# A change to a kernel

A Trainium2 kernel in raw Bass. Each change is traced through the code before it is run; then its result is given, and at the end why.

## The inputs

From the reference program:

~~~python
kernel_name = 'mk_cond_seq_d2_seqx_r2_79ede9'
~~~

The reference program's inputs, by name, type and shape:

~~~text
x: float32 [64, 128, 512]
cond_2048: float32 [64, 1024]
mask_BxSx1_fk1: float32 [64, 128, 1]
mask_BxS_ff1: float32 [64, 128]
L0_cond_ln_w: float32 [512]
L0_cond_ln_b: float32 [512]
L0_cond_Wq: float32 [512, 512]
L0_cond_bq: float32 [512]
L0_cond_Wk: float32 [512, 512]
L0_cond_bk: float32 [512]
L0_cond_Wv: float32 [512, 512]
L0_cond_bv: float32 [512]
L0_cond_W_emb: float32 [1024, 1024]
L0_cond_b_emb: float32 [1024]
L0_cond_ln2_w: float32 [512]
L0_cond_ln2_b: float32 [512]
L0_cond_W_out: float32 [512, 512]
L0_cond_b_out: float32 [512]
L1_cond_norm_w: float32 [512]
L1_cond_norm_b: float32 [512]
L1_cond_q_w: float32 [512, 512]
L1_cond_q_b: float32 [512]
L1_cond_k_w: float32 [512, 512]
L1_cond_k_b: float32 [512]
L1_cond_v_w: float32 [512, 512]
L1_cond_v_b: float32 [512]
L1_cond_emb_w: float32 [1024, 1024]
L1_cond_emb_b: float32 [1024]
L1_cond_sb_norm_w: float32 [512]
L1_cond_sb_norm_b: float32 [512]
L1_cond_out_w: float32 [512, 512]
L1_cond_out_b: float32 [512]
~~~

## The kernel

This version passes the check below. Parts that the changes do not touch are left out, as marked.

~~~python
from contextlib import ExitStack
from itertools import islice, zip_longest
import concourse.bass as bass
from concourse import mybir
F32 = mybir.dt.float32
F32R = mybir.dt.float32r
ALU = mybir.AluOpType
ACT = mybir.ActivationFunctionType
AX_X = mybir.AxisListType.X
P = 128
PAIR = 2
RING = 3
BIG = -1000000.0
EPS = 1e-5
def load_rows(sp, x, xr, pair, slot, arrived):
    sp.dma_start(xr[:, slot], x[bass.ds(pair * PAIR, PAIR)].rearrange("b t d -> t b d")).then_inc(arrived, 16)
def seq(per, pair, k):
    return pair * per + k
def f32(ap):
    return ap.bitcast(F32)
def build(nc, T, out):
    x_d, cond_d = T["x"], T["cond_2048"]
    B, S, D = x_d.shape
    TE = cond_d.shape[1]
    NP = B // PAIR
    C = D // P
# ... lines 27 to 29 left out
    KE = TE // P
    assert S == P and D1 == 32 and D0 == 64 and NP > 4
    x1_d = nc.dram_tensor("x_between_layers", [B, S, D], F32).ap()
    mask_d = nc.dram_tensor("mask_parts", [2, 2, B, S], F32).ap()
    root = ExitStack()
    with root:
        def sem(name):
            return root.enter_context(nc.semaphore(name))
        def sb(ctx, name, shape, dt=F32):
            return ctx.enter_context(nc.sbuf_tensor(name, shape, dt))
        ps = [root.enter_context(nc.psum_tensor(f"bank{i}", [P, 512], F32)) for i in range(8)]
        w_hi = sb(root, "w_hi", [P, 4, C, D], F32R)
        w_lo = sb(root, "w_lo", [P, 4, C, D], F32R)
        ident = sb(root, "ident", [P, P])
        ones = sb(root, "ones", [1, P])
        bias_all = sb(root, "bias_all", [P, 3, D])
        half_gain = sb(root, "half_gain", [P, 2, C, B])
        half_shift = sb(root, "half_shift", [P, 2, C, B])
        vec = sb(root, "vec", [P, 64])
        mask_col = sb(root, "mask_col", [P, 2, B])
        mask_off = sb(root, "mask_off", [P, B])
# ... lines 51 to 56 stand in the diff
        at = 0
        for name in ("L0_cond_ln_w", "L0_cond_ln_b", "L0_cond_ln2_w", "L0_cond_ln2_b", "L0_cond_b_emb",
                     "L1_cond_norm_w", "L1_cond_norm_b", "L1_cond_sb_norm_w", "L1_cond_sb_norm_b",
# ... lines 60 to 63 left out
        n_vec = at
        def vcol(name, c):
            r = vec_rows[name][0] + c
            return vec[:, r:r + 1]
        mats = [[("L0_cond_Wq", "L0_cond_bq"), ("L0_cond_Wk", "L0_cond_bk"), ("L0_cond_Wv", "L0_cond_bv"),
                 ("L0_cond_W_out", "L0_cond_b_out")],
                [("L1_cond_q_w", "L1_cond_q_b"), ("L1_cond_k_w", "L1_cond_k_b"), ("L1_cond_v_w", "L1_cond_v_b"),
# ... lines 71 to 92 stand in the diff
    for c in range(C):
        last = nc.scalar.activation(w_hi[:, n, c, :], raw[n][:, c, :], ACT.Copy, scale=gain(c))
    return last
def low_part_of(nc, w_hi, w_lo, raw, n, C, gain):
    if gain is None:
        return nc.vector.tensor_tensor(w_lo[:, n], raw[n][:], f32(w_hi[:, n]), ALU.subtract)
    for c in range(C):
        last = nc.vector.scalar_tensor_tensor(w_lo[:, n, c, :], raw[n][:, c, :], gain(c), f32(w_hi[:, n, c, :]),
# ... lines 101 to 108 stand in the diff
        mask_in = sb(ctx, "mask_in", [B, 2, P])
        mask_top = sb(ctx, "mask_top", [B, 2])
        mask_hi = sb(ctx, "mask_hi", [B, 2, P], F32R)
# ... lines 112 to 130 stand in the diff
        vec_ps, vec_ready = sem("vec_ps"), sem("vec_ready")
        mask_ps, mask_step, mask_out = sem("mask_ps"), sem("mask_step"), sem("mask_out")
        mask_off_ready = sem("mask_off_ready")
        tanh_ready, cond_step = sem("tanh_ready"), sem("cond_step")
# ... lines 135 to 143 stand in the diff
            return None if n == 3 else lambda c: vcol("L0_cond_ln_w", c)
        loads = [(cond[:], T["cond_2048"]),
                 (mask_in[:, 0, :], T["mask_BxSx1_fk1"].rearrange("b s o -> b (s o)")),
                 (mask_in[:, 1, :], T["mask_BxS_ff1"])]
        loads2 = []
        for name, (r, n) in vec_rows.items():
            if r < 2 * C:
                loads.append((vec_in[r:r + n, :], T[name].rearrange("(c p) -> c p", p=P)))
            else:
                loads2.append((vec_in2[r - 2 * C:r - 2 * C + n, :], T[name].rearrange("(c p) -> c p", p=P)))
        block = ctx.enter_context(nc.Block())
        @block.sync
# ... lines 156 to 176 stand in the diff
            sp.wait_ge(mask_out, 32)
        @block.gpsimd
        def _(pool):
            nc.gpsimd.memset(ident[:], 0.0).then_inc(zeroed, 1)
# ... lines 181 to 184 left out
            nc.gpsimd.memset(neg_half[:], -0.5)
            nc.gpsimd.memset(ones[:], 1.0).then_inc(consts_ready, 1)
            nc.gpsimd.memset(f32(key_bias[:]), 0.0).then_inc(cleared, 1)
# ... lines 188 to 193 stand in the diff
            nc.scalar.activation(cond_tanh[:], cond[:], ACT.Tanh, scale=0.5).then_inc(tanh_ready, 1)
            act.wait_ge(vec_ps, 1)
            nc.scalar.activation(vec[:, 0:2 * C], ps[0][:, 0:2 * C], ACT.Copy).then_inc(vec_ready, 1)
            act.wait_ge(mask_ps, 1)
            nc.scalar.activation(mask_col[:], ps[1][:, 0:2 * B].rearrange("p (l b) -> p l b", l=2), ACT.Copy)
            act.wait_ge(cond_ps, 1)
# ... lines 200 to 208 stand in the diff
            nc.scalar.activation(vec[:, 2 * C:n_vec], ps[0][:, 2 * C:n_vec], ACT.Copy).then_inc(vec_ready, 1)
# ... lines 210 to 213 left out
        def _(dve):
# ... lines 215 to 225 left out
            for n in range(2):
                last = nc.vector.tensor_scalar(mask_in[:, n, :], mask_in[:, n, :], mask_top[:, n:n + 1], None,
                                               ALU.subtract)
            last.then_inc(mask_step, 1)
            dve.wait_ge(mask_step, 4)
# ... lines 231 to 274 stand in the diff
            pe.wait_ge(small_in, 16 * len(loads))
            nc.tensor.transpose(ps[0][:, 0:2 * C], vec_in[:], ident[0:2 * C, 0:2 * C]).then_inc(vec_ps, 1)
            for n in range(2):
                last = nc.tensor.transpose(ps[1][:, n * B:(n + 1) * B], mask_in[:, n, :], ident[0:B, 0:B])
            last.then_inc(mask_ps, 1)
            pe.wait_ge(cond_step, 1)
            for k in range(KE):
                last = nc.tensor.transpose(ps[2][:, k * B:(k + 1) * B], cond_tanh[:, k * P:(k + 1) * P],
# ... lines 283 to 291 stand in the diff
                                            start=(c == 0), stop=(c == C - 1))
                last.then_inc(bias_ps, 1)
# ... lines 294 to 321 stand in the diff
                nc.tensor.matmul(ps[BIAS_BANKS[k]][:, :], ones[:], bias_in[:, n, :], start=True,
                                 stop=True).then_inc(bias_all_ps, 1)
def second_weights(nc, mats, T, sem, sb, ps, w_hi, w_lo, raw, raw_in, ones, bias_all, qk_bias, vec, vec_rows, vcol,
                   x1_d, xr, x_in, bias_ps, rows_stored, B, D, C):
    with ExitStack() as ctx:
        bias_in = sb(ctx, "bias_in1", [1, 2, D])
        bias_loaded = sem("bias_loaded1")
        bias_step, split = sem("bias_step1"), sem("split1")
# ... lines 330 to 391 left out
    last = None
    for last in steps:
# ... lines 394 to 398 left out
def woven(one, other, n=None):
    for _ in islice(zip_longest(one, other), n):
        pass
def bodies(eng, NP, body):
    body(0, True, True, False)
    with eng.Fori(1, NP - 2) as i:
# ... lines 405 to 411 stand in the diff
    BQ, BV, BO = range(3)
    HB = 2
# ... lines 414 to 422 stand in the diff
    q_exp = sb(ctx, "q_exp", [P, PAIR, D])
    qT = sb(ctx, "qT", [P, PAIR, C, P])
    k_rows = sb(ctx, "k_rows", [P, PAIR, C, P])
    v = sb(ctx, "v", [P, PAIR, H, DV])
    k_sum = sb(ctx, "k_sum", [P, PAIR, C])
    q_sum = sb(ctx, "q_sum", [P, PAIR, H])
    att = sb(ctx, "att", [P, PAIR, C, DY])
# ... lines 430 to 432 left out
    hs = sb(ctx, "hs", [P, PAIR, C, P])
# ... lines 434 to 457 stand in the diff
        sp.wait_ge(s["rows_preset"], 1)
        def load_masks(pair, slot):
            for n, r in enumerate((64, 96)):
                sp.dma_start(f32(mask_rows[r:r + 1, slot, :]),
                             mask_d[0, n, bass.ds(pair * PAIR, PAIR)].rearrange("b t -> (b t)").unsqueeze(0))\
# ... lines 463 to 470 stand in the diff
                sp.dma_start(x1_d[prev * PAIR + b], x1[:, b]).then_inc(stored, 16)
        def body(i, first, more, last):
            if not first:
                store(i - 1)
                sp.wait_ge(stored, seq(16 * PAIR, i - 1, 16 * PAIR))
            if more:
                sp.wait_ge(x_in, seq(16, i, 32))
# ... lines 478 to 483 stand in the diff
    def _(pool):
        nc.gpsimd.memset(f32(mask_rows[:]), 1.0).then_inc(s["rows_preset"], 1)
        def inverse_root(n, var, e, to, var_eps_sem, rstd_sem, pair):
            nc.gpsimd.tensor_tensor(e[:], var[:, :, 1], eps[:], ALU.add).then_inc(var_eps_sem, 1)
            pool.wait_ge(var_eps_sem, seq(1, pair, 1))
            nc.gpsimd.tensor_tensor(to[:], e[:], neg_half[:], ALU.pow).then_inc(rstd_sem, 1)
# ... lines 490 to 495 stand in the diff
            pool.wait_ge(s["var"], seq(1, pair, 1))
            inverse_root(1, mv, ve, rstd, s["var_eps"], s["rstd"], pair)
# ... lines 498 to 502 left out
        def biases(pair, slot, first):
# ... lines 504 to 509 left out
            nc.gpsimd.tensor_copy(mask_now[:], mask_col[:, 0, bass.ds(pair * PAIR, PAIR)]).then_inc(s["masks"], 1)
            pool.wait_ge(s["masks"], seq(1, pair, 1))
            for b in range(PAIR):
# ... lines 513 to 519 stand in the diff
                end(i - 1)
# ... lines 521 to 530 left out
    def _(dve):
        nc.vector.memset(v[:], 1.0)
        nc.vector.memset(att[:], 0.0).then_inc(s["preset"], 1)
        dve.wait_ge(s["preset"], 1)
# ... lines 535 to 541 stand in the diff
            nc.vector.tensor_copy(seen[:], eps[:, 0:1])
            for b in range(PAIR):
                last = nc.vector.bn_aggr(mv[:, b], stats[:, b])
            last.then_inc(s["var"], 1)
        def norm(pair, slot):
            dve.wait_ge(s["rstd"], seq(1, pair, 1))
            for b in range(PAIR):
                nc.vector.tensor_scalar(xn[:, b], xr[:, slot, b], mv[:, b, 0:1], rstd[:, b:b + 1], ALU.subtract,
                                        ALU.mult).then_inc(s["xn"], 1)
        def x_low(pair, banks):
            for b in range(PAIR):
                dve.wait_ge(s["xT_hi"], seq(PAIR, pair, b + 1))
                nc.vector.tensor_tensor(xT_lo[:, :, b, :], banks[b][:, :].rearrange("p (c t) -> p c t", c=C),
                                        f32(xT_hi[:, :, b, :]), ALU.subtract).then_inc(s["xT_lo"], 1)
# ... lines 556 to 570 left out
            nc.vector.tensor_tensor(x1[:, b], ps[b][:, :], xr[:, slot, b], ALU.add).then_inc(s["x1"], 1)
# ... lines 572 to 607 left out
        def outputs(i):
            for b in range(PAIR):
# ... lines 610 to 627 left out
                nc.vector.bn_stats(stats_y[:, b], z[:, b]).then_inc(s["y_stats"], 1)
            dve.wait_ge(s["y_stats"], seq(PAIR, i, PAIR))
            nc.vector.tensor_copy(seen[:], eps[:, 0:1])
# ... lines 631 to 639 stand in the diff
            key_maxima(i)
# ... lines 641 to 646 left out
            if not last:
                norm(i + 1, (i + 1) % RING)
            values(i, 0)
# ... lines 650 to 661 stand in the diff
        end_norm(NP - 1)
# ... lines 663 to 666 left out
    def _(act):
        def x_high(pair, banks):
            for b in range(PAIR):
                act.wait_ge(s["xT_ps"], seq(PAIR, pair, b + 1))
                nc.scalar.activation(xT_hi[:, :, b, :], banks[b][:, :].rearrange("p (c t) -> p c t", c=C),
                                     ACT.Copy).then_inc(s["xT_hi"], 1)
# ... lines 673 to 696 left out
        def h_high(prev):
            for b in range(PAIR):
                act.wait_ge(s["silu"], seq(PAIR, prev, b + 1))
                nc.scalar.activation(h_hi[:, :, b, :], hs[:, b], ACT.Copy).then_inc(s["h_hi"], 1)
        def query_T(i):
            for b in range(PAIR):
                act.wait_ge(s["q_tr"], seq(PAIR, i, b + 1))
# ... lines 704 to 710 stand in the diff
            if not first:
# ... lines 712 to 724 left out
    def _(pe):
        pe.wait_ge(s["preset"], 2)
        def x_transposed(pair):
            for b in range(PAIR):
                pe.wait_ge(s["xn"], seq(PAIR, pair, b + 1))
                for c in range(C):
                    last = nc.tensor.transpose(ps[2 + b][:, c * P:(c + 1) * P], xn[:, b, c * P:(c + 1) * P], ident[:])
                last.then_inc(s["xT_ps"], 1)
# ... lines 733 to 744 left out
        def weights_turned(i, b):
            pe.wait_ge(s["q_exp"], seq(PAIR, i, b + 1))
            pe.wait_ge(s["v"], seq(PAIR, i, PAIR))
            for c in range(C):
                done = nc.tensor.transpose(ps[(6, 4)[b]][:, c * P:(c + 1) * P], q_exp[:, b, c * P:(c + 1) * P],
                                           ident[:])
            done.then_inc(s["q_tr"], 1)
# ... lines 752 to 758 stand in the diff
                dst = ps[f // 2][:, (f % 2) * PAIR * P:(f % 2 + 1) * PAIR * P]
                nc.tensor.matmul(dst, key_bias[:, f * P:(f + 1) * P], mask_rows[:, i % RING, :],
# ... lines 761 to 763 left out
                done = run(project_features(nc, w_hi, w_lo, K, f, xT_hi, xT_lo, dst, C, False))
# ... lines 765 to 770 left out
            for b in range(PAIR):
                run(project_rows(nc, w_hi, w_lo, V, xT_hi, xT_lo, b, ps[4 + b], C)).then_inc(s["v_ps"], 1)
            pe.wait_ge(s["k_exp"], seq(2, i, 2))
# ... lines 774 to 780 stand in the diff
            outputs1 = () if first else out_rows(i - 1, 1)
            run(islice(outputs1, 7))
            for b in range(PAIR):
# ... lines 784 to 787 left out
                for c in range(C):
                    for r in range(2):
                        rows = slice(DH * r, DH * r + DH)
                        done = nc.tensor.matmul(ps[A_BANKS[b]][rows, c * DV:(c + 1) * DV], k_rows[:, b, c, rows],
                                                v[:, b, 2 * c + r, :], start=True, stop=True,
# ... lines 793 to 798 stand in the diff
                for c in range(C):
# ... lines 800 to 806 stand in the diff
            for f in range(C):
# ... lines 808 to 813 left out
        z_transposed(NP - 1)
# ... lines 815 to 821 stand in the diff
    HB = 512 // P
    HY = H // 2
    xn = sb(ctx, "xn1", [P, PAIR, D])
    xT_hi = sb(ctx, "xT_hi1", [P, C, PAIR, P], F32R)
    xT_lo = sb(ctx, "xT_lo1", [P, C, PAIR, P], F32R)
# ... lines 827 to 841 left out
    h_hi = sb(ctx, "h_hi1", [P, C, PAIR, P], F32R)
    h_lo = sb(ctx, "h_lo1", [P, C, PAIR, P], F32R)
    y_out = sb(ctx, "y_out", [P, PAIR, D])
    stats = sb(ctx, "stats1", [P, PAIR, 6])
    stats_y = sb(ctx, "stats_y1", [P, PAIR, 6])
    mv = sb(ctx, "mv1", [P, PAIR, 2])
    mv_y = sb(ctx, "mv_y1", [P, PAIR, 2])
    ve = sb(ctx, "ve1", [P, PAIR])
    ve_y = sb(ctx, "ve_y1", [P, PAIR])
    rstd = sb(ctx, "rstd1", [P, PAIR])
    rstd_y = sb(ctx, "rstd_y1", [P, PAIR])
    gains = sb(ctx, "gains1", [P, 2, C, PAIR])
    mask_now = sb(ctx, "mask_now1", [P, PAIR])
    v_bias = sb(ctx, "v_bias1", [P, PAIR, D])
    seen = sb(ctx, "seen1", [P, 1])
    s = {n: sem("l1_" + n) for n in (
# ... lines 858 to 863 stand in the diff
    V_BANKS = (4, 6)
# ... lines 865 to 867 left out
    O_BANKS = (5, 4)
    X_BANKS = (7, 6)
    T_BANKS = (7, 0)
    block = ctx.enter_context(nc.Block())
    @block.sync
    def _(sp):
        def load_masks(pair):
            for a in range(HC):
                sp.dma_start(f32(mask_rows[DH * a:DH * a + 2, :]),
                             mask_d[1, :, bass.ds(pair * PAIR, PAIR)].rearrange("r b t -> r (b t)"))\
                    .then_inc(s["masks_in"], 16)
        def store(prev, b):
# ... lines 880 to 885 stand in the diff
                store(i - 1, 1)
                sp.wait_ge(s["stored"], seq(16 * PAIR, i - 1, 16 * PAIR))
# ... lines 888 to 899 left out
    def _(pool):
        def end_rstd(prev, b):
            pool.wait_ge(s["y_var"], seq(PAIR, prev, b + 1))
            nc.gpsimd.tensor_tensor(ve_y[:, b:b + 1], mv_y[:, b, 1:2], eps[:, 0:1], ALU.add).then_inc(s["y_var_eps"], 1)
            pool.wait_ge(s["y_var_eps"], seq(PAIR, prev, b + 1))
# ... lines 905 to 910 stand in the diff
            pool.wait_ge(s["var"], seq(1, pair, 1))
            nc.gpsimd.tensor_tensor(ve[:], mv[:, :, 1], eps[:], ALU.add).then_inc(s["var_eps"], 1)
            pool.wait_ge(s["var_eps"], seq(1, pair, 1))
            nc.gpsimd.tensor_tensor(rstd[:], ve[:], neg_half[:], ALU.pow).then_inc(s["rstd"], 1)
# ... lines 915 to 923 left out
            nc.gpsimd.tensor_copy(mask_now[:], mask_col[:, 1, bass.ds(pair * PAIR, PAIR)]).then_inc(s["masks"], 1)
# ... lines 925 to 949 left out
    def _(dve):
        def row_stats(pair, slot):
            dve.wait_ge(x_in, seq(16, pair, 16) if not isinstance(pair, int) or pair > 0 else 32)
            for b in range(PAIR):
                nc.vector.bn_stats(stats[:, b], xr[:, slot, b]).then_inc(s["stats"], 1)
            dve.wait_ge(s["stats"], seq(PAIR, pair, PAIR))
            nc.vector.tensor_copy(seen[:], eps[:, 0:1])
            for b in range(PAIR):
                last = nc.vector.bn_aggr(mv[:, b], stats[:, b])
            last.then_inc(s["var"], 1)
        def norm(pair, slot):
            dve.wait_ge(s["rstd"], seq(1, pair, 1))
            for b in range(PAIR):
                nc.vector.tensor_scalar(xn[:, b], xr[:, slot, b], mv[:, b, 0:1], rstd[:, b:b + 1], ALU.subtract,
                                        ALU.mult).then_inc(s["xn"], 1)
        def x_low(pair, b):
            dve.wait_ge(s["xT_hi"], seq(PAIR, pair, b + 1))
            nc.vector.tensor_tensor(xT_lo[:, :, b, :], ps[X_BANKS[b]][:, :].rearrange("p (c t) -> p c t", c=C),
                                    f32(xT_hi[:, :, b, :]), ALU.subtract).then_inc(s["xT_lo"], 1)
# ... lines 969 to 1016 left out
            nc.vector.scalar_tensor_tensor(hs[:, b], th[:, b], 1.0, g[:, b], ALU.add, ALU.mult).then_inc(s["silu"], 1)
# ... lines 1018 to 1039 left out
        def body(i, first, more, last):
# ... lines 1041 to 1057 left out
            maxima(i, 0, (2, 3))
            if not first:
# ... lines 1060 to 1073 stand in the diff
            end_outputs(NP - 1, b)
            end_norm(NP - 1, b)
# ... lines 1076 to 1083 left out
        def x_high(pair, b):
            act.wait_ge(s["xT_ps"], seq(PAIR, pair, b + 1))
            nc.scalar.activation(xT_hi[:, :, b, :], ps[X_BANKS[b]][:, :].rearrange("p (c t) -> p c t", c=C),
                                 ACT.Copy).then_inc(s["xT_hi"], 1)
# ... lines 1088 to 1168 left out
    def _(pe):
        def x_transposed(pair, b):
            pe.wait_ge(s["xn"], seq(PAIR, pair, b + 1))
            for c in range(C):
                last = nc.tensor.transpose(ps[X_BANKS[b]][:, c * P:(c + 1) * P], xn[:, b, c * P:(c + 1) * P], ident[:])
            last.then_inc(s["xT_ps"], 1)
# ... lines 1175 to 1235 left out
        def turned(prev, b):
            for q in range(C + 1):
                if q == 0 or q == C:
                    pe.wait_ge(s["yT"], seq(2 * PAIR, prev, 2 * b + (1 if q == 0 else 2)))
                dst = ps[Y_BANKS[b][0]][:, q * P:(q + 1) * P] if q < C else ps[Y_BANKS[b][1]][:, 0:P]
                last = nc.tensor.transpose(dst, prob[:, b, q, :], ident[:])
                if q == C:
                    last.then_inc(s["y_ps"], 1)
                yield
# ... lines 1245 to 1263 left out
        def body(i, first, more, last):
# ... lines 1265 to 1289 left out
            if first:
                pe.wait_ge(s["preset"], 2)
            pe.wait_ge(s["v"], seq(PAIR, i, 1))
            if not first:
# ... lines 1294 to 1300 stand in the diff
                x_transposed(i + 1, 1)
# ... lines 1302 to 1304 left out
            if not last:
# ... lines 1306 to 1311 stand in the diff
            weight_scores(NP - 1, b)
# ... lines 1313 to 1341 left out
~~~

## The check

Each version is built for the chip and then run in the instruction-level simulator with its race detector on. The run must end, and the outputs must be finite and agree with the reference within bounds. A version can fail by a data race, a semaphore race, a deadlock, NaN or inf, wrong values, a read of memory that it has not written, or a refusal by the build. The simulator fills memory that was never written with NaN and refuses most reads of bytes that still belong to an earlier tile.

## Change 1, to the kernel above

~~~diff
--- before.py
+++ after.py
@@ -51,6 +51,7 @@
         qk_bias = sb(root, "qk_bias", [P, 2, C])
         xr = sb(root, "xr", [P, RING, PAIR, D])
         x_in = [sem("l0_x_in"), sem("l1_x_in")]
+        cond_T = sb(root, "cond_T", [P, KE, B])
         eps = sb(root, "eps", [P, 2])
         neg_half = sb(root, "neg_half", [P, 2])
         vec_rows = {}
@@ -71,22 +72,98 @@
                  ("L1_cond_out_w", "L1_cond_out_b")]]
         raw1_in = [sem(f"raw1_in{n}") for n in range(4)]
         bias1_ps, stored0 = sem("bias1_ps"), sem("l0_stored")
+        e = [{n: sem(f"l{l}_emb_{n}") for n in ("in0", "in1", "in2", "in3", "ps", "rows", "T_ps", "scale", "shift",
+                                                 "done")} for l in range(2)]
+        emb_w = (T["L0_cond_W_emb"], T["L1_cond_emb_w"])
+        emb_v = (("L0_cond_b_emb", "L0_cond_ln2_w", "L0_cond_ln2_b"),
+                 ("L1_cond_emb_b", "L1_cond_sb_norm_w", "L1_cond_sb_norm_b"))
+        emb = [Embedding(nc, e[l], emb_w[l], cond_T, half_gain[:, l], half_shift[:, l], ident,
+                         [[vcol(n, c) for c in range(T[n].shape[0] // P)] for n in emb_v[l]], B, D, C, KE)
+               for l in range(2)]
         with ExitStack() as both:
             raw1 = [sb(both, f"raw1_{n}", [P, C, D]) for n in range(4)]
             with ExitStack() as ctx:
                 key_bias = sb(ctx, "key_bias", [P, D], F32R)
+                xn = sb(ctx, "xn", [P, PAIR, D])
+                xT_hi = sb(ctx, "xT_hi", [P, C, PAIR, P], F32R)
+                xT_lo = sb(ctx, "xT_lo", [P, C, PAIR, P], F32R)
+                stats = sb(ctx, "stats", [P, PAIR, 6])
+                mv = sb(ctx, "mv", [P, PAIR, 2])
+                ve = sb(ctx, "ve", [P, PAIR])
+                rstd = sb(ctx, "rstd", [P, PAIR])
+                seen = sb(ctx, "seen", [P, 1])
+                x_tiles = (xn, xT_hi, xT_lo, stats, mv, ve, rstd, seen)
+                s = {n: sem("l0_" + n) for n in (
+                    "preset", "rows_preset", "masks_in", "masks", "v_bias", "x_biased", "stats", "var", "var_eps",
+                    "rstd", "xn", "xT_ps", "xT_hi", "xT_lo", "kT_ps", "k_neg", "k_exp", "q_ps", "q", "q_max", "q_less",
+                    "q_exp", "v_ps", "v", "q_tr", "k_tr", "qT", "k_rows", "att_ps", "k_sum", "att", "y_ps", "q_sum",
+                    "y", "y_stats", "y_var", "y_var_eps", "y_rstd", "z", "z_ps", "gains", "g", "tanh", "silu", "h_hi",
+                    "h_lo", "o_ps", "x1")}
                 setup(nc, mats[0], T, sem, sb, ps, ident, ones, w_hi, w_lo, bias_all, key_bias, half_gain,
                       half_shift, vec, vec_rows, n_vec, vcol, mask_col, mask_off, mask_d, eps, neg_half, x_d, xr,
-                      x_in[0], raw1, B, D, C, KE)
-                layer0(nc, ctx, sem, sb, ps, x_d, x1_d, xr, x_in[0], w_hi, w_lo, ident, bias_all, key_bias,
+                      x_in[0], emb[0], raw1, cond_T, x_tiles, s, B, D, C, KE)
+                layer0(nc, ctx, s, x_tiles, emb[0], sem, sb, ps, x_d, x1_d, xr, x_in[0], w_hi, w_lo, ident, bias_all, key_bias,
                        half_gain, half_shift, mask_col, mask_d, eps, neg_half,
                        [T[w] for w, _ in mats[1]], raw1, raw1_in, bias1_ps,
                        [vcol("L1_cond_norm_b", c) for c in range(C)], stored0, B, NP, D, C, H0, D0)
             second_weights(nc, mats[1], T, sem, sb, ps, w_hi, w_lo, raw1, raw1_in, ones, bias_all, qk_bias, vec,
                            vec_rows, vcol, x1_d, xr, x_in[1], bias1_ps, stored0, B, D, C)
         with ExitStack() as ctx:
-            layer1(nc, ctx, sem, sb, ps, x1_d, out, xr, x_in[1], w_hi, w_lo, ident, bias_all, qk_bias,
+            layer1(nc, ctx, emb[1], sem, sb, ps, x1_d, out, xr, x_in[1], w_hi, w_lo, ident, bias_all, qk_bias,
                    half_gain, half_shift, mask_col, mask_off, mask_d, eps, neg_half, B, NP, D, C, HC, H1, D1)
+class Embedding:
+    PARTS = 4
+    def __init__(self, nc, s, w, cond_T, half_gain, half_shift, ident, columns, B, D, C, KE):
+        self.nc, self.s, self.w, self.cond_T = nc, s, w, cond_T
+        self.half_gain, self.half_shift, self.ident = half_gain, half_shift, ident
+        self.bias, self.norm_gain, self.norm_shift = columns
+        self.B, self.D, self.C, self.KE = B, D, C, KE
+        self.wide = 2 * D // self.PARTS
+    def room(self, parts, rows, one_scale, shift):
+        self.parts = [r[:].rearrange("p c d -> p (c d)").rearrange("p (k f) -> p k f", k=self.KE) for r in parts]
+        self.rows, self.one_scale, self.shift = rows, one_scale, shift
+    def load(self, sp, parts):
+        for q, part in enumerate(parts):
+            view = part[:].rearrange("p c d -> p (c d)").rearrange("p (k f) -> p k f", k=self.KE)
+            sp.dma_start(view, self.w[:, q * self.wide:(q + 1) * self.wide].rearrange("(k p) n -> p k n", p=P))\
+                .then_inc(self.s[f"in{q}"], 16)
+    def products(self, pe, bank):
+        for q in range(0, self.PARTS, 2):
+            for t in range(2):
+                pe.wait_ge(self.s[f"in{q + t}"], 16)
+            at = q // 2 * self.wide
+            for k in range(self.KE):
+                for t in range(2):
+                    last = self.nc.tensor.matmul(bank[self.B * t:self.B * t + self.B, at:at + self.wide],
+                                                 self.cond_T[:, k, :], self.parts[q + t][:, k, :], start=(k == 0),
+                                                 stop=(k == self.KE - 1), tile_position=(0, self.B * t))
+        last.then_inc(self.s["ps"], 1)
+    def copy_rows(self, dve, bank):
+        dve.wait_ge(self.s["ps"], 1)
+        self.nc.vector.tensor_copy(self.rows[:], bank[:, :]).then_inc(self.s["rows"], 1)
+    def turned(self, pe, bank):
+        pe.wait_ge(self.s["rows"], 1)
+        for c in range(self.C):
+            last = self.nc.tensor.transpose(bank[:, c * P:(c + 1) * P], self.rows[:, c * P:(c + 1) * P], self.ident[:])
+        last.then_inc(self.s["T_ps"], 1)
+    def gains(self, dve, bank):
+        nc, B, C = self.nc, self.B, self.C
+        dve.wait_ge(self.s["T_ps"], 1)
+        for c in range(C):
+            at = (c % 2) * P + (c // 2) * B
+            nc.vector.tensor_scalar(self.one_scale[:, c, :], bank[:, at:at + B], self.bias[c], 1.0, ALU.add, ALU.add)
+            last = nc.vector.tensor_scalar(self.shift[:, c, :], bank[:, self.wide + at:self.wide + at + B],
+                                           self.bias[C + c], None, ALU.add)
+        last.then_inc(self.s["scale"], 1)
+        dve.wait_ge(self.s["scale"], 1)
+        for c in range(C):
+            nc.vector.tensor_scalar(self.half_gain[:, c, :], self.one_scale[:, c, :], self.norm_gain[c], 0.5,
+                                    ALU.mult, ALU.mult)
+            last = nc.vector.scalar_tensor_tensor(self.shift[:, c, :], self.one_scale[:, c, :], self.norm_shift[c],
+                                                  self.shift[:, c, :], ALU.mult, ALU.add)
+        last.then_inc(self.s["shift"], 1)
+        dve.wait_ge(self.s["shift"], 1)
+        nc.vector.tensor_scalar(self.half_shift, self.shift[:], 0.5, None, ALU.mult).then_inc(self.s["done"], 1)
 def high_part(nc, w_hi, raw, n, C, gain):
     if gain is None:
         return nc.scalar.activation(w_hi[:, n], raw[n][:], ACT.Copy)
@@ -101,8 +178,8 @@
                                               ALU.mult, ALU.subtract)
     return last
 def setup(nc, mats, T, sem, sb, ps, ident, ones, w_hi, w_lo, bias_all, key_bias, half_gain, half_shift,
-          vec, vec_rows, n_vec, vcol, mask_col, mask_off, mask_d, eps, neg_half, x_d, xr, x_in, emb_room, B, D, C,
-          KE):
+          vec, vec_rows, n_vec, vcol, mask_col, mask_off, mask_d, eps, neg_half, x_d, xr, x_in, emb, emb_room,
+          cond_T, x_tiles, s, B, D, C, KE):
     with ExitStack() as ctx:
         vec_in = sb(ctx, "vec_in", [2 * C, P])
         vec_in2 = sb(ctx, "vec_in2", [n_vec - 2 * C, P])
@@ -112,19 +189,12 @@
         mask_lo = sb(ctx, "mask_lo", [B, 2, P], F32R)
         cond = sb(ctx, "cond", [B, KE * P])
         cond_tanh = sb(ctx, "cond_tanh", [B, KE * P])
-        cond_T = sb(ctx, "cond_T", [P, KE, B])
         raw = [sb(ctx, f"raw0_{n}", [P, C, D]) for n in range(4)]
         bias_in = sb(ctx, "bias_in0", [1, 4, D])
-        EMB_RING, EMB_PARTS = 4, 8
-        DE = 2 * 2 * D // EMB_PARTS
-        w_emb = [r[:].rearrange("p c d -> p (c d)").rearrange("p (k f) -> p k f", k=KE) for r in emb_room]
-        emb_rows = sb(ctx, "emb_rows", [P, D])
-        one_scale = sb(ctx, "one_scale", [P, 2, C, B])
-        shift = sb(ctx, "shift", [P, 2, C, B])
+        xn, xT_hi, xT_lo, stats, mv, ve, rstd, seen = x_tiles
         small_in, small_in2 = sem("small_in"), sem("small_in2")
         bias_loaded = sem("bias_loaded0")
         raw_in = [sem(f"raw_in0_{n}") for n in range(4)]
-        emb_in = [sem(f"emb_in{q}") for q in range(EMB_PARTS)]
         zeroed, cleared = sem("zeroed"), sem("cleared0")
         ident_ready = sem("ident_ready")
         consts_ready = sem("consts_ready")
@@ -135,9 +205,8 @@
         cond_ps, cond_ready = sem("cond_ps"), sem("cond_ready")
         bias_ps, bias_step, split = sem("bias_ps0"), sem("bias_step0"), sem("split0")
         bias_all_ps = sem("bias_all_ps0")
-        emb_ps, emb_copied = sem("emb_ps"), sem("emb_copied")
-        emb_T_ps, emb_step = sem("emb_T_ps"), sem("emb_step")
-        EMB_BANKS, EMB_T_BANKS = (4, 5), (2, 1)
+        X_BANKS = (4, 2)
+        WEIGHTS = (1, 0, 2, 3)
         BIAS_BANKS = (3, 6, 7)
         off = vec_rows["L0_cond_ln_b"][0]
         def gain(n):
@@ -156,21 +225,16 @@
         def _(sp):
             for dst, src in loads:
                 sp.dma_start(dst, src).then_inc(small_in, 16)
-            for n, (w, b) in enumerate(mats):
-                sp.dma_start(raw[n][:], T[w].rearrange("(c p) n -> p c n", p=P)).then_inc(raw_in[n], 16)
+            load_rows(sp, x_d, xr, 0, 0, x_in)
+            for n in WEIGHTS:
+                sp.dma_start(raw[n][:], T[mats[n][0]].rearrange("(c p) n -> p c n", p=P)).then_inc(raw_in[n], 16)
             for n, (w, b) in enumerate(mats):
                 sp.dma_start(bias_in[:, n, :], T[b].rearrange("(o d) -> o d", o=1)).then_inc(bias_loaded, 16)
             for dst, src in loads2:
                 sp.dma_start(dst, src).then_inc(small_in2, 16)
-            for q in range(EMB_PARTS):
-                name = ("L0_cond_W_emb", "L1_cond_emb_w")[q // 4]
-                if q >= EMB_RING:
-                    sp.wait_ge(emb_ps, (q - EMB_RING) // 2 + 1)
-                sp.dma_start(w_emb[q % EMB_RING],
-                             T[name][:, (q % 4) * DE:(q % 4 + 1) * DE].rearrange("(k p) n -> p k n", p=P))\
-                    .then_inc(emb_in[q], 16)
-            for pair in range(2):
-                load_rows(sp, x_d, xr, pair, pair, x_in)
+            sp.wait_ge(x_in, 16)
+            load_rows(sp, x_d, xr, 1, 1, x_in)
+            emb.load(sp, emb_room)
             sp.wait_ge(mask_step, 6)
             for n, part in enumerate((mask_hi, mask_lo)):
                 sp.dma_start(mask_d[:, n].rearrange("l b t -> b l t"), f32(part[:])).then_inc(mask_out, 16)
@@ -188,6 +252,11 @@
             pool.wait_ge(cleared, 1)
             nc.gpsimd.memset(f32(key_bias[64:65, :]), 1.0)
             nc.gpsimd.memset(f32(key_bias[96:97, :]), 1.0).then_inc(cleared, 1)
+            pool.wait_ge(cleared, 2)
+            pool.wait_ge(s["var"], 1)
+            nc.gpsimd.tensor_tensor(ve[:], mv[:, :, 1], eps[:], ALU.add).then_inc(s["var_eps"], 1)
+            pool.wait_ge(s["var_eps"], 1)
+            nc.gpsimd.tensor_tensor(rstd[:], ve[:], neg_half[:], ALU.pow).then_inc(s["rstd"], 1)
         @block.scalar
         def _(act):
             act.wait_ge(small_in, 16 * len(loads))
@@ -200,9 +269,13 @@
             nc.scalar.activation(cond_T[:], ps[2][:, 0:KE * B].rearrange("p (k b) -> p k b", k=KE),
                                  ACT.Copy, scale=0.5).then_inc(cond_ready, 1)
             act.wait_ge(mask_ps, 2)
-            nc.scalar.activation(mask_off[:], ps[EMB_BANKS[1]][:, 0:B], ACT.Copy).then_inc(mask_off_ready, 1)
+            nc.scalar.activation(mask_off[:], ps[5][:, 0:B], ACT.Copy).then_inc(mask_off_ready, 1)
+            for b in range(PAIR):
+                act.wait_ge(s["xT_ps"], b + 1)
+                nc.scalar.activation(xT_hi[:, :, b, :], ps[X_BANKS[b]][:, :].rearrange("p (c t) -> p c t", c=C),
+                                     ACT.Copy).then_inc(s["xT_hi"], 1)
             act.wait_ge(vec_ready, 1)
-            for n in range(4):
+            for n in WEIGHTS:
                 act.wait_ge(raw_in[n], 16)
                 high_part(nc, w_hi, raw, n, C, gain(n)).then_inc(split, 1)
             act.wait_ge(vec_ps, 2)
@@ -231,44 +304,37 @@
             nc.vector.tensor_copy(mask_hi[:], mask_in[:]).then_inc(mask_step, 1)
             dve.wait_ge(mask_step, 5)
             nc.vector.tensor_tensor(mask_lo[:], mask_in[:], f32(mask_hi[:]), ALU.subtract).then_inc(mask_step, 1)
+            dve.wait_ge(x_in, 16)
+            for b in range(PAIR):
+                nc.vector.bn_stats(stats[:, b], xr[:, 0, b]).then_inc(s["stats"], 1)
+            dve.wait_ge(s["stats"], PAIR)
+            dve.wait_ge(consts_ready, 1)
+            nc.vector.tensor_copy(seen[:], eps[:, 0:1])
+            for b in range(PAIR):
+                last = nc.vector.bn_aggr(mv[:, b], stats[:, b])
+            last.then_inc(s["var"], 1)
+            dve.wait_ge(s["rstd"], 1)
+            for b in range(PAIR):
+                nc.vector.tensor_scalar(xn[:, b], xr[:, 0, b], mv[:, b, 0:1], rstd[:, b:b + 1], ALU.subtract,
+                                        ALU.mult).then_inc(s["xn"], 1)
+            for b in range(PAIR):
+                dve.wait_ge(s["xT_hi"], b + 1)
+                nc.vector.tensor_tensor(xT_lo[:, :, b, :], ps[X_BANKS[b]][:, :].rearrange("p (c t) -> p c t", c=C),
+                                        f32(xT_hi[:, :, b, :]), ALU.subtract).then_inc(s["xT_lo"], 1)
             dve.wait_ge(vec_ready, 1)
-            for n in range(4):
-                dve.wait_ge(split, n + 1)
+            for k, n in enumerate(WEIGHTS):
+                dve.wait_ge(split, k + 1)
                 low_part_of(nc, w_hi, w_lo, raw, n, C, gain(n))
             dve.wait_ge(bias_loaded, 64)
             dve.wait_ge(cleared, 2)
             for n in range(3):
-                dve.wait_ge(bias_ps, n + 1)
+                dve.wait_ge(bias_ps, WEIGHTS.index(n) + 1)
                 last = nc.vector.tensor_tensor(bias_in[:, n, :], ps[BIAS_BANKS[n]][0:1, :], bias_in[:, n, :], ALU.add)
             last.then_inc(bias_step, 1)
             dve.wait_ge(bias_step, 1)
             nc.vector.tensor_copy(key_bias[0:1, :], bias_in[:, 1, :]).then_inc(bias_step, 1)
             dve.wait_ge(bias_step, 2)
             nc.vector.tensor_tensor(key_bias[32:33, :], bias_in[:, 1, :], f32(key_bias[0:1, :]), ALU.subtract)
-            for n, pre in enumerate((("L0_cond_b_emb", "L0_cond_ln2_w", "L0_cond_ln2_b"),
-                                     ("L1_cond_emb_b", "L1_cond_sb_norm_w", "L1_cond_sb_norm_b"))):
-                be, gw, gb = pre
-                dve.wait_ge(emb_ps, 2 * (n + 1))
-                nc.vector.tensor_copy(emb_rows[:], ps[EMB_BANKS[n]][:, :]).then_inc(emb_copied, 1)
-                dve.wait_ge(vec_ready, 2)
-                dve.wait_ge(emb_T_ps, n + 1)
-                turned = ps[EMB_T_BANKS[n]]
-                for c in range(C):
-                    at = (c % 2) * P + (c // 2) * B
-                    nc.vector.tensor_scalar(one_scale[:, n, c, :], turned[:, at:at + B], vcol(be, c),
-                                            1.0, ALU.add, ALU.add)
-                    last = nc.vector.tensor_scalar(shift[:, n, c, :], turned[:, DE + at:DE + at + B],
-                                                   vcol(be, C + c), None, ALU.add)
-                last.then_inc(emb_step, 1)
-                dve.wait_ge(emb_step, 3 * n + 1)
-                for c in range(C):
-                    nc.vector.tensor_scalar(half_gain[:, n, c, :], one_scale[:, n, c, :], vcol(gw, c), 0.5,
-                                            ALU.mult, ALU.mult)
-                    last = nc.vector.scalar_tensor_tensor(shift[:, n, c, :], one_scale[:, n, c, :], vcol(gb, c),
-                                                          shift[:, n, c, :], ALU.mult, ALU.add)
-                last.then_inc(emb_step, 1)
-                dve.wait_ge(emb_step, 3 * n + 2)
-                nc.vector.tensor_scalar(half_shift[:, n], shift[:, n], 0.5, None, ALU.mult).then_inc(emb_step, 1)
         @block.tensor
         def _(pe):
             pe.wait_ge(ident_ready, 1)
@@ -283,9 +349,16 @@
                                            ident[0:B, 0:B])
             last.then_inc(cond_ps, 1)
             pe.wait_ge(mask_step, 4)
-            nc.tensor.transpose(ps[EMB_BANKS[1]][:, 0:B], mask_in[:, 1, :], ident[0:B, 0:B]).then_inc(mask_ps, 1)
+            nc.tensor.transpose(ps[5][:, 0:B], mask_in[:, 1, :], ident[0:B, 0:B]).then_inc(mask_ps, 1)
+            pe.wait_ge(cond_ready, 1)
+            for b in range(PAIR):
+                pe.wait_ge(s["xn"], b + 1)
+                for c in range(C):
+                    last = nc.tensor.transpose(ps[X_BANKS[b]][:, c * P:(c + 1) * P], xn[:, b, c * P:(c + 1) * P],
+                                               ident[:])
+                last.then_inc(s["xT_ps"], 1)
             pe.wait_ge(vec_ready, 1)
-            for n in range(3):
+            for n in WEIGHTS[:3]:
                 pe.wait_ge(raw_in[n], 16)
                 for c in range(C):
                     last = nc.tensor.matmul(ps[BIAS_BANKS[n]][0:1, :], vec[:, off + c:off + c + 1], raw[n][:, c, :],
@@ -294,28 +367,6 @@
             pe.wait_ge(small_in2, 16 * len(loads2))
             rest = n_vec - 2 * C
             nc.tensor.transpose(ps[0][:, 2 * C:n_vec], vec_in2[:], ident[0:rest, 0:rest]).then_inc(vec_ps, 1)
-            pe.wait_ge(cond_ready, 1)
-            def emb_turned(n):
-                pe.wait_ge(emb_copied, n + 1)
-                for c in range(C):
-                    last = nc.tensor.transpose(ps[EMB_T_BANKS[n]][:, c * P:(c + 1) * P],
-                                               emb_rows[:, c * P:(c + 1) * P], ident[:])
-                last.then_inc(emb_T_ps, 1)
-            for q in range(0, EMB_PARTS, 2):
-                for t in range(2):
-                    pe.wait_ge(emb_in[q + t], 16)
-                if q == 4:
-                    pe.wait_ge(mask_off_ready, 1)
-                at = (q % 4) // 2 * DE
-                for k in range(KE):
-                    for t in range(2):
-                        last = nc.tensor.matmul(ps[EMB_BANKS[q // 4]][B * t:B * t + B, at:at + DE], cond_T[:, k, :],
-                                                w_emb[(q + t) % EMB_RING][:, k, :], start=(k == 0),
-                                                stop=(k == KE - 1), tile_position=(0, B * t))
-                last.then_inc(emb_ps, 1)
-                if q == 4:
-                    emb_turned(0)
-            emb_turned(1)
             pe.wait_ge(bias_step, 1)
             pe.wait_ge(consts_ready, 1)
             for k, n in enumerate((0, 2, 3)):
@@ -405,7 +456,7 @@
         body(i, False, True, False)
     body(NP - 2, False, False, False)
     body(NP - 1, False, False, True)
-def layer0(nc, ctx, sem, sb, ps, x_d, x1_d, xr, x_in, w_hi, w_lo, ident, bias_all, key_bias,
+def layer0(nc, ctx, s, x_tiles, emb, sem, sb, ps, x_d, x1_d, xr, x_in, w_hi, w_lo, ident, bias_all, key_bias,
            half_gain, half_shift, mask_col, mask_d, eps, neg_half, next_w, next_raw, next_in, next_bias_ps,
            next_norm_b, stored, B, NP, D, C, H, DH):
     Q, K, V, O = range(4)
@@ -414,9 +465,7 @@
     DV = DH + 1
     DY = P + HB
     A_BANKS = (6, 2)
-    xn = sb(ctx, "xn", [P, PAIR, D])
-    xT_hi = sb(ctx, "xT_hi", [P, C, PAIR, P], F32R)
-    xT_lo = sb(ctx, "xT_lo", [P, C, PAIR, P], F32R)
+    xn, xT_hi, xT_lo, stats, mv, ve, rstd, seen = x_tiles
     k_neg = sb(ctx, "k_neg", [P, C, PAIR])
     k_exp = sb(ctx, "k_exp", [P, C, PAIR, P])
     q_max = sb(ctx, "q_max", [P, PAIR, H])
@@ -434,24 +483,15 @@
     h_hi = sb(ctx, "h_hi", [P, C, PAIR, P], F32R)
     h_lo = sb(ctx, "h_lo", [P, C, PAIR, P], F32R)
     x1 = sb(ctx, "x1", [P, PAIR, D])
-    stats = sb(ctx, "stats", [P, PAIR, 6])
     stats_y = sb(ctx, "stats_y", [P, PAIR, 6])
-    mv = sb(ctx, "mv", [P, PAIR, 2])
     mv_y = sb(ctx, "mv_y", [P, PAIR, 2])
-    ve = sb(ctx, "ve", [P, PAIR])
     ve_y = sb(ctx, "ve_y", [P, PAIR])
-    rstd = sb(ctx, "rstd", [P, PAIR])
     rstd_y = sb(ctx, "rstd_y", [P, PAIR])
     gains = sb(ctx, "gains", [P, 2, C, PAIR])
     mask_now = sb(ctx, "mask_now", [P, PAIR])
     v_bias = sb(ctx, "v_bias", [P, PAIR, D])
     mask_rows = sb(ctx, "mask_rows", [P, RING, PAIR * P], F32R)
-    seen = sb(ctx, "seen", [P, 1])
-    s = {n: sem("l0_" + n) for n in (
-        "preset", "rows_preset", "masks_in", "masks", "v_bias", "x_biased", "stats", "var", "var_eps", "rstd", "xn", "xT_ps", "xT_hi", "xT_lo",
-        "kT_ps", "k_neg", "k_exp", "q_ps", "q", "q_max", "q_less", "q_exp", "v_ps", "v", "q_tr", "k_tr", "qT", "k_rows",
-        "att_ps", "k_sum", "att", "y_ps", "q_sum", "y", "y_stats", "y_var", "y_var_eps", "y_rstd", "z", "z_ps", "gains",
-        "g", "tanh", "silu", "h_hi", "h_lo", "o_ps", "x1")}
+    emb.room(next_raw, sb(ctx, "emb_rows0", [P, D]), sb(ctx, "one_scale0", [P, C, B]), sb(ctx, "shift0", [P, C, B]))
     block = ctx.enter_context(nc.Block())
     @block.sync
     def _(sp):
@@ -463,8 +503,6 @@
                     .then_inc(s["masks_in"], 16)
         load_masks(0, 0)
         load_masks(1, 1)
-        for w, dst, arrived in zip(next_w, next_raw, next_in):
-            sp.dma_start(dst[:], w.rearrange("(c p) n -> p c n", p=P)).then_inc(arrived, 16)
         def store(prev):
             for b in range(PAIR):
                 sp.wait_ge(s["x1"], seq(PAIR, prev, b + 1))
@@ -478,6 +516,10 @@
                 sp.wait_ge(s["masks_in"], seq(32, i, 64))
                 load_rows(sp, x_d, xr, i + 2, (i + 2) % RING, x_in)
                 load_masks(i + 2, (i + 2) % RING)
+            if first:
+                sp.wait_ge(emb.s["ps"], 1)
+                for w, dst, arrived in zip(next_w, next_raw, next_in):
+                    sp.dma_start(dst[:], w.rearrange("(c p) n -> p c n", p=P)).then_inc(arrived, 16)
         bodies(sp, NP, body)
         store(NP - 1)
     @block.gpsimd
@@ -490,6 +532,7 @@
         def end(prev):
             pool.wait_ge(s["y_var"], seq(1, prev, 1))
             inverse_root(0, mv_y, ve_y, rstd_y, s["y_var_eps"], s["y_rstd"], prev)
+            pool.wait_ge(emb.s["done"], 1)
             nc.gpsimd.tensor_copy(gains[:, 0], half_gain[:, 0, :, bass.ds(prev * PAIR, PAIR)])
             nc.gpsimd.tensor_copy(gains[:, 1], half_shift[:, 0, :, bass.ds(prev * PAIR, PAIR)]).then_inc(s["gains"], 1)
         def norm(pair):
@@ -513,7 +556,6 @@
                 last = nc.gpsimd.tensor_tensor(v_bias[:, b], bias_all[:, BV, :],
                                                mask_now[:, b:b + 1].broadcast_to([P, D]), ALU.mult)
             last.then_inc(s["v_bias"], 1)
-        norm(0)
         biases(0, 0, True)
         def body(i, first, more, last):
             if not first:
@@ -535,7 +577,7 @@
         nc.vector.memset(att[0:64, :, :, P:P + 1], 1.0)
         nc.vector.memset(att[64:128, :, :, P + 1:P + 2], 1.0).then_inc(s["preset"], 1)
         def row_stats(pair, slot):
-            dve.wait_ge(x_in, seq(16, pair, 16) if not isinstance(pair, int) or pair > 0 else 32)
+            dve.wait_ge(x_in, seq(16, pair, 16))
             for b in range(PAIR):
                 nc.vector.bn_stats(stats[:, b], xr[:, slot, b]).then_inc(s["stats"], 1)
             dve.wait_ge(s["stats"], seq(PAIR, pair, PAIR))
@@ -631,9 +673,6 @@
             for b in range(PAIR):
                 last = nc.vector.bn_aggr(mv_y[:, b], stats_y[:, b])
             last.then_inc(s["y_var"], 1)
-        row_stats(0, 0)
-        norm(0, 0)
-        x_low(0, (ps[2], ps[3]))
         def body(i, first, more, last):
             if not first:
                 end_norm(i - 1)
@@ -650,12 +689,16 @@
             values(i, 1)
             if not last:
                 x_low(i + 1, (ps[2], ps[3]))
-            if not first:
+            if first:
+                emb.copy_rows(dve, ps[0])
+            else:
                 end_add(i - 1, (i - 1) % RING, 0)
             key_rows(i, 0)
             key_rows(i, 1)
             weights_of(i)
-            if not first:
+            if first:
+                emb.gains(dve, ps[1])
+            else:
                 end_add(i - 1, (i - 1) % RING, 1)
             outputs(i)
         bodies(dve, NP, body)
@@ -704,7 +747,6 @@
                 nc.scalar.activation(qT[:, b], ps[(6, 4)[b]][:, :].rearrange("p (c t) -> p c t", c=C),
                                      ACT.Copy).then_inc(s["qT"], 1)
         act.wait_ge(s["preset"], 2)
-        x_high(0, (ps[2], ps[3]))
         def body(i, first, more, last):
             key_exps(i)
             query_exps(i, 0)
@@ -752,7 +794,6 @@
             for c in range(C):
                 done = nc.tensor.transpose(ps[(7, 5)[b]][:, c * P:(c + 1) * P], k_exp[:, c, b, :], ident[:])
             done.then_inc(s["k_tr"], 1)
-        x_transposed(0)
         def body(i, first, more, last):
             pe.wait_ge(s["masks_in"], 64 if first else seq(32, i, 32))
             for f in range(C):
@@ -774,7 +815,9 @@
             if not last:
                 pe.wait_ge(s["q_less"], seq(PAIR, i, PAIR))
                 x_transposed(i + 1)
-            if not first:
+            if first:
+                emb.products(pe, ps[0])
+            else:
                 run(out_rows(i - 1, 0))
             weights_turned(i, 0)
             weights_turned(i, 1)
@@ -793,6 +836,8 @@
                                                 tile_position=(0, DH * r))
                 done.then_inc(s["att_ps"], 1)
             run(outputs1)
+            if first:
+                emb.turned(pe, ps[1])
             for b in range(PAIR):
                 banks = ((4, 5), (6, 7))[b]
                 pe.wait_ge(s["att"], seq(PAIR, i, b + 1))
@@ -800,7 +845,9 @@
                     done = nc.tensor.matmul(ps[banks[c // 2]][:, (c % 2) * DY:(c % 2 + 1) * DY], qT[:, b, c, :],
                                             att[:, b, c, :], start=True, stop=True)
                 done.then_inc(s["y_ps"], 1)
-            if not first:
+            if first:
+                pe.wait_ge(emb.s["done"], 1)
+            else:
                 pe.wait_ge(s["x1"], seq(PAIR, i - 1, PAIR))
         def next_bias(n):
             pe.wait_ge(next_in[n], 16)
@@ -815,7 +862,7 @@
         next_bias(1)
         for b in range(PAIR):
             run(out_rows(NP - 1, b))
-def layer1(nc, ctx, sem, sb, ps, x1_d, out, xr, x_in, w_hi, w_lo, ident, bias_all, qk_bias,
+def layer1(nc, ctx, emb, sem, sb, ps, x1_d, out, xr, x_in, w_hi, w_lo, ident, bias_all, qk_bias,
            half_gain, half_shift, mask_col, mask_off, mask_d, eps, neg_half, B, NP, D, C, HC, H, DH):
     Q, K, V, O = range(4)
     BV, BO = 1, 2
@@ -858,6 +905,8 @@
         "preset", "rows_preset", "stats", "var", "var_eps", "rstd", "xn", "xT_ps", "xT_hi", "xT_lo", "masks", "v_bias", "x_biased",
         "qk_ps", "k", "q", "masks_in", "mask_add", "v_ps", "v", "s_ps", "top", "top_ps", "top_T", "w_ps", "prob", "yT_ps", "yT", "y_ps", "p_sum", "y", "y_stats", "y_var", "y_var_eps", "y_rstd", "z",
         "z_ps", "gains", "g", "tanh", "silu", "h_hi", "h_lo", "o_ps", "out", "stored")}
+    emb_parts = [sb(ctx, f"emb_part{q}", [P, C, D]) for q in range(emb.PARTS)]
+    emb.room(emb_parts, sb(ctx, "emb_rows1", [P, D]), sb(ctx, "one_scale1", [P, C, B]), sb(ctx, "shift1", [P, C, B]))
     QK_BANKS = ((0, 1), (2, 3))
     W_BANKS = (4, 5, 6, 7)
     Y_BANKS = ((4, 5), (6, 7))
@@ -880,6 +929,7 @@
             sp.wait_ge(s["out"], seq(PAIR, prev + 1, b + 1))
             sp.dma_start(out[prev * PAIR + b], y_out[:, b]).then_inc(s["stored"], 16)
         load_masks(0)
+        emb.load(sp, emb_parts)
         def body(i, first, more, last):
             if not first:
                 store(i - 1, 0)
@@ -905,6 +955,7 @@
             nc.gpsimd.tensor_tensor(rstd_y[:, b:b + 1], ve_y[:, b:b + 1], neg_half[:, 0:1],
                                     ALU.pow).then_inc(s["y_rstd"], 1)
         def end_gains(prev):
+            pool.wait_ge(emb.s["done"], 1)
             nc.gpsimd.tensor_copy(gains[:, 0], half_gain[:, 1, :, bass.ds(prev * PAIR, PAIR)])
             nc.gpsimd.tensor_copy(gains[:, 1], half_shift[:, 1, :, bass.ds(prev * PAIR, PAIR)]).then_inc(s["gains"], 1)
         def norm(pair):
@@ -1060,14 +1111,18 @@
                 end_silu(i - 1, 1)
             if not last:
                 x_low(i + 1, 0)
-            if not first:
+            if first:
+                emb.copy_rows(dve, ps[O_BANKS[0]])
+            else:
                 low_part(i - 1, 1)
                 end_add(i - 1, (i - 1) % RING, 0)
             maxima(i, 1, (2, 3))
             if not last:
                 x_low(i + 1, 1)
             maxima(i, 1, (0, 1))
-            if not first:
+            if first:
+                emb.gains(dve, ps[O_BANKS[1]])
+            else:
                 end_add(i - 1, (i - 1) % RING, 1)
         bodies(dve, NP, body)
         for b in range(PAIR):
@@ -1294,7 +1349,9 @@
                 z_transposed(i - 1, 1)
             if not last:
                 x_transposed(i + 1, 0)
-            if not first:
+            if first:
+                emb.products(pe, ps[O_BANKS[0]])
+            else:
                 run(out_rows(i - 1, 0))
             if not last:
                 pe.wait_ge(s["v"], seq(PAIR, i, PAIR))
@@ -1306,6 +1363,9 @@
                 pe.wait_ge(s["xT_lo"], seq(PAIR, i + 1, 1))
             shift_row(i, 0)
             run(outputs1)
+            if first:
+                emb.turned(pe, ps[O_BANKS[1]])
+                pe.wait_ge(emb.s["done"], 1)
         bodies(pe, NP, body)
         shift_row(NP - 1, 1)
         for b in range(PAIR):
~~~

### Trace

1. Hunks in diff order.
- Root: adds `cond_T` [128, KE, 64].
- `build`: adds two sets of ten `emb` semaphores and two `Embedding` objects. Eight x tiles and layer 0's `s` now exist before `setup`; the call lists change.
- `Embedding`: `load`, `products`, `copy_rows`, `turned`, `gains`.
- `setup`: embedding code goes. Pair 0's statistics, norm, transposes and hi/lo split arrive on banks 4 and 2. Weight order becomes (1, 0, 2, 3), and `emb.load` fills `raw1`.
- `layer0`: prologues for pair 0 go, `next_raw` loads move behind `emb.s["ps"]`, the first trip runs the embedding on banks 0 and 1, and Pool waits for `done`.
- `layer1`: gets four part tiles and does the same on banks 5 and 4.

2. Signatures. `setup` receives `x_in[0], emb[0], raw1, cond_T, x_tiles, s, B, D, C, KE`, as its definition lists. `layer0` receives `nc, ctx, s, x_tiles, emb[0], sem` and `layer1` `nc, ctx, emb[1], sem`; both match. The `vcol` columns are built after `vec_rows` is filled.

3. Shapes. `H0`-style constants agree with D=512, C=4, B=64. `wide = 2 * D // 4` = 256, equal to the old `DE`. The view "p (k f)" over C·D=2048 elements needs KE=8, as the old view did. `products` writes partitions 64t to 64t+63 and columns 0–255, then 256–511. For features, chunk c has t=c//2 and half c%2, so after the transpose it sits at (c%2)·128+(c//2)·64, exactly `at`; shift adds 256. Values agree.

4. Can the two open groups in one bank spoil each other? The groups for t=0 and t=1 are on partitions 0–63 and 64–127, different quadrants; the Trainium skill's PSUM page makes the clear per bank and per written quadrant. The q=2 start clears bits of groups already finished. Both operands are F32 in SBUF, and the tile position equals the output's start partition.

5. `x_in`. Pair 0 gives 16, and `sp.wait_ge(x_in, 16)` precedes pair 1's load, so DVE's wait for 16 can be met only by pair 0. Layer 0's `row_stats(1)` waits for 32; pair 2 is issued only after SP's wait for 32. No mixing of increments.

6. Pool in `setup`. It waits `cleared` 2, after the `neg_half` memset, then `s["var"]` 1. DVE reaches `var` after `x_in`, `stats` 2 and `consts_ready` 1. Then `var_eps` 1 and `rstd` 1. The eps memset itself is in left-out lines; the old code also read eps in Pool's pair-0 norm. DVE waits `rstd` before reading `mv` and `rstd`, and `rstd` follows `var`, so `mv` is complete too.

7. Banks in `setup`. Bank 2 held the cond transposes; ACT reads them and raises `cond_ready`, and PE's `pe.wait_ge(cond_ready, 1)` stands before the x transposes. Bank 4 has no earlier printed user. Bank 5 keeps the mask transpose, and the old overwrite of it in this block is gone, so losing the `mask_off_ready` wait is harmless there. ACT and DVE touch X banks after `xT_ps` and `xT_hi` respectively.

8. Circular wait in `setup`? ACT needs `xT_ps`, which needs PE after `cond_ready` (earlier on ACT) and `xn`; `xn` needs `rstd`, which needs `var`, which needs x and the constants. DVE raises `mask_step` 4 before its x work, freeing PE. Only later does DVE wait for `split`. No cycle.

9. Weight order. ACT raises `split` in order 1, 0, 2, 3; DVE waits k+1 in that order. `bias_ps` values for n=0,1,2 become 2, 1, 3 by `WEIGHTS.index(n) + 1`. Correct.

10. Removed `dve.wait_ge(vec_ready, 2)`: `gains` reads late `vec` columns in the next block. Is the block end an ordering point? The baseline's final `w_lo` and `key_bias` writes feed layer 0's PE across that block end; this read takes it as ordering the late `vec` columns. In-flight embedding DMAs are guarded separately by `in0`–`in3` ≥ 16.

11. Layer 0 counts. Setup leaves `stats` 2, `var` 1, `var_eps` 1, `rstd` 1, and 2 each for `xn`, `xT_ps`, `xT_hi`, `xT_lo`. These are the values the deleted prologues left, so pair 1 continues with 4, 2, 2, 2 and 4. All five engines lose their pair-0 part consistently.

12. Layer 0, trip 0. Bank 0 last held key features; PE passed `k_exp` ≥ 2 before `products`. PE then goes `products`, `weights_turned`, att, `turned`, y. DVE goes `copy_rows` (ps), `key_rows`, `weights_of`, `gains` (T_ps), `outputs`. `turned` needs only `rows`, raised before `key_rows`; y needs `att`, raised before `gains`. PE ends with `emb.s["done"]`, so trip 1 overwrites banks 0 and 1 after DVE's reads. Middle and last trips keep the `x1` wait.

13. Could `next_raw` be overwritten early? SP waits `emb.s["ps"]`, attached to the last matmul; matmuls complete in program order per the Trainium skill's TensorE page. PE's progress to it does not need those loads.

14. `gains` hazards. `one_scale` and `shift` reads wait `scale`; `half_shift` waits `shift`; Pool copies wait `done`. The chain includes the `half_gain` writes through `shift`.

15. Layer 1, trip 0. `products` uses bank 5 where later trips place `out_rows(i-1, 0)`. Bank 4 held v of b=0; `pe.wait_ge(s["v"], seq(PAIR, i, 1))` precedes. DVE: `x_low(1,0)`, `copy_rows`, maxima, `x_low(1,1)`, maxima, `gains`. PE: `x_transposed(1,0)`, `products`, `x_transposed(1,1)`, `shift_row`, `turned`, then waits `done`. No printed wait closes a loop. Left-out lines hold `shift_row`'s banks.

16. Space in layer 0, KiB: root about 90 with `cond_T`; `raw1` 32; `key_bias` 2; x tiles 12.2; printed layer tiles about 47.3; three unseen ones at 4 each, 12; embedding 4. About 199.6 against 208. Layer 1 gains 38 (parts 32, others 4, `cond_T` 2), but fifteen tile lines are left out, so its total cannot be formed. `setup` comes near 188.

17. Forecast. The riskiest new accesses are the embedding's use of banks 0/1 and 5/4; `k_exp`, `v` and `done` close those. The residual doubts are layer 1's space and unseen lines. The version should pass.

Verdict before the run: it passes the check (chance of passing: 83 in 100).

### Result

The version passed the check. It also gave the right result on a Trainium2 chip.

## Why change 1 passed

A near version failed with a data race:

~~~text
RaceCondition: Serialization hazard (Pool instruction with Q7 core 0 writing SBUF partitions 64-79 then Pool instruction with Q7 core 4 writing SBUF partitions 64-79): the earlier instruction is Pool instruction #12 and engine Pool is only synchronized with Pool instructions through #11 when the current instruction issues; two Q7 cores both reading, or both writing, the same 16 SBUF partitions at the same time can corrupt data and hang the Pool engine (seen on trn2 hardware). Make the Pool engine wait for the earlier instruction's completion before it issues the current one.
Earlier instruction:
[cut]
~~~

From that version to this one:

~~~diff
--- before.py
+++ after.py
@@ -253,4 +253,5 @@
             nc.gpsimd.memset(f32(key_bias[64:65, :]), 1.0)
             nc.gpsimd.memset(f32(key_bias[96:97, :]), 1.0).then_inc(cleared, 1)
+            pool.wait_ge(cleared, 2)
             pool.wait_ge(s["var"], 1)
             nc.gpsimd.tensor_tensor(ve[:], mv[:, :, 1], eps[:], ALU.add).then_inc(s["var_eps"], 1)
~~~

The weakest place is the Pool code added at the end of `setup`. Just before it, Pool writes `key_bias[64:65, :]` and `key_bias[96:97, :]`. Cores count from the operand's start partition, so in the first of these core 0 writes partitions 64-79's group. The new `tensor_tensor(ve[:], ...)` starts at partition 0, so core 4 writes 64-79.

The near version lacks only `pool.wait_ge(cleared, 2)`. Its message names Pool #12, core 0, then core 4 on 64-79, with Pool synchronized only through #11. Likely #12 is the `key_bias[64:65, :]` memset and #11 the full clear covered by `cleared` 1.

`pool.wait_ge(s["var"], 1)` does not help: DVE reaches `var` through `consts_ready`, which is raised before the clears. The added wait needs `cleared` 2, which the `key_bias[96:97, :]` memset raises. That memset also starts on core 0, after the 64 one.

The deciding rule comes from the message: Pool must wait for the earlier instruction's completion before it issues one in which another core makes the same kind of access, both reading or both writing, to the same 16 partitions. The Trainium skill supports its base: consecutive Pool instructions are no barrier between Q7 cores. Before the change the memsets were the last printed Pool work in that block, with the block end after them.

The trace in hindsight. Step 6 came nearest: it cites Pool's wait for `cleared` 2, but never asks which cores write partitions 64-79. Step 17 put the main risk on PSUM banks instead, so the run's near failure was not foreseen.

Step 11 is false in "All five engines lose their pair-0 part": the diff removes layer 0 prologues from four, Pool `norm(0)`, DVE, ACT and PE; SP there loses only its early `next_raw` loads.

Steps 12, 15 and 16 leaned on left-out lines (the `att` increment, `shift_row`'s banks, unseen tiles). The passing result settles space in layer 1 and those orderings for the check; the chip run gave the right result.

To carry over. When Pool work is appended after a Pool write that starts at a nonzero partition, count the Q7 cores from each operand's start and look for a completion wait wherever different cores meet on the same 16 partitions.
